# Clock-warming matmuls in the head loop of the second attention

A Trainium2 kernel in raw Bass, reviewed for correctness before it was run.

## The reference

~~~python
import numpy as np
import jax
import jax.numpy as jnp
def _softmax(x, axis=-1):
    return jax.nn.softmax(x, axis=axis)
def _gelu(x):
    return jax.nn.gelu(x, approximate=True)
def _silu(x):
    return jax.nn.silu(x)
def _sigmoid(x):
    return jax.nn.sigmoid(x)
def _layernorm(x, axis=-1, eps=1e-05):
    m = jnp.mean(x, axis=axis, keepdims=True)
    v = jnp.var(x, axis=axis, keepdims=True)
    return (x - m) / jnp.sqrt(v + eps)
def _scatter_add(tgt, idx, src, axis=0):
    return tgt.at[idx].add(src)
def _segment_sum(src, seg, n):
    return jax.ops.segment_sum(src, seg, n)
kernel_name = 'mk_macaron_d2_jaxref_r8_098385'
def setup_inputs(seed: int=0):
    np.random.seed(seed)
    _w = jnp.asarray
    def _L0_attn_setup():
        import jax, jax.numpy as jnp
        import numpy as np
        import math
        D = 32
        N = 256
        B = 8
        N_PLUS_1 = 256
        key = jax.random.key(seed)
        k1, k2, k3, k4, k5 = jax.random.split(key, 5)
        scale = 1.0 / math.sqrt(D)
        return {'Z_in': jax.random.normal(k1, (B, D + 1, N), dtype=jnp.float32), 'A_l': jax.random.normal(k2, (D, D), dtype=jnp.float32) * scale, 'r_l': jax.random.normal(k3, (1,), dtype=jnp.float32), 'B_l': jax.random.normal(k4, (D, D), dtype=jnp.float32) * scale, 'C_l': jax.random.normal(k5, (D, D), dtype=jnp.float32) * scale}
    _L0_attn_in = _L0_attn_setup()
    def _L0_ffn_setup():
        import jax, jax.numpy as jnp
        import numpy as np
        H = 256
        I = 1024
        MI = 128
        E = 8
        K = 2
        B, S = (2, 128)
        EPS = 1e-06
        ROOT = H ** (-0.5)
        def _rms(x, w=None, eps=EPS):
            ms = jnp.mean(x * x, axis=-1, keepdims=True) + eps
            y = x * jax.lax.rsqrt(ms)
            return y * w if w is not None else y
        def _gelu_tanh(x):
            return jax.nn.gelu(x, approximate=True)
        key = jax.random.key(seed)
        ks = jax.random.split(key, 10)
        s = 0.02
        return {'hidden_states': jax.random.normal(ks[0], (B, S, H), jnp.float32), 'rn_pre1': jnp.ones((H,), jnp.float32), 'rn_pre2': jnp.ones((H,), jnp.float32), 'rn_post1': jnp.ones((H,), jnp.float32), 'rn_post2': jnp.ones((H,), jnp.float32), 'rn_post': jnp.ones((H,), jnp.float32), 'w_gate': jax.random.normal(ks[1], (H, I), jnp.float32) * s, 'w_up': jax.random.normal(ks[2], (H, I), jnp.float32) * s, 'w_down': jax.random.normal(ks[3], (I, H), jnp.float32) * s, 'router_w': jax.random.normal(ks[4], (H, E), jnp.float32) * s, 'router_scale': jnp.ones((H,), jnp.float32), 'per_expert_scale': jnp.ones((E,), jnp.float32), 'we_gate': jax.random.normal(ks[5], (E, H, MI), jnp.float32) * s, 'we_up': jax.random.normal(ks[6], (E, H, MI), jnp.float32) * s, 'we_down': jax.random.normal(ks[7], (E, MI, H), jnp.float32) * s}
    _L0_ffn_in = _L0_ffn_setup()
    def _L1_attn_setup():
        import jax, jax.numpy as jnp
        import numpy as np
        HIDDEN = 256
        HEADS = 16
        HEAD_DIM = HIDDEN // HEADS
        KV_DIM = 128
        SLOPE = 0.0625
        def alibi_bias(seq_len):
            i = jnp.arange(seq_len)[:, None]
            j = jnp.arange(seq_len)[None, :]
            return jnp.where(j <= i, -SLOPE * (i - j).astype(jnp.float32), -jnp.inf)
        key = jax.random.key(seed)
        ks = jax.random.split(key, 6)
        B, S = (2, 256)
        s = 0.02
        return {'hidden_states': jax.random.normal(ks[0], (B, S, HIDDEN), jnp.float32), 'w_dkv': jax.random.normal(ks[1], (KV_DIM, HIDDEN), jnp.float32) * s, 'w_q': jax.random.normal(ks[2], (HIDDEN, HIDDEN), jnp.float32) * s, 'w_uk': jax.random.normal(ks[3], (HIDDEN, KV_DIM), jnp.float32) * s, 'w_uv': jax.random.normal(ks[4], (HIDDEN, KV_DIM), jnp.float32) * s, 'w_o': jax.random.normal(ks[5], (HIDDEN, HIDDEN), jnp.float32) * s}
    _L1_attn_in = _L1_attn_setup()
    def _L1_ffn_setup():
        import jax, jax.numpy as jnp
        import numpy as np
        TOP_K = 4
        key = jax.random.key(seed)
        k1, k2, k3, k4 = jax.random.split(key, 4)
        B, S, D, E, H, O = (4, 256, 256, 8, 128, 256)
        scale = 0.02
        return {'x': jax.random.normal(k1, (B, S, D), dtype=jnp.float32), 'wg': jax.random.normal(k2, (D, E), dtype=jnp.float32) * scale, 'w1': jax.random.normal(k3, (E, H, D), dtype=jnp.float32) * scale, 'w2': jax.random.normal(k4, (E, O, H), dtype=jnp.float32) * scale}
    _L1_ffn_in = _L1_ffn_setup()
    _d = {'L0_attn_Z_in': _L0_attn_in['Z_in'], 'L0_attn_A_l': _L0_attn_in['A_l'], 'L0_attn_r_l': _L0_attn_in['r_l'], 'L0_attn_B_l': _L0_attn_in['B_l'], 'L0_attn_C_l': _L0_attn_in['C_l'], 'L0_ffn_rn_pre1': _L0_ffn_in['rn_pre1'], 'L0_ffn_rn_pre2': _L0_ffn_in['rn_pre2'], 'L0_ffn_rn_post1': _L0_ffn_in['rn_post1'], 'L0_ffn_rn_post2': _L0_ffn_in['rn_post2'], 'L0_ffn_rn_post': _L0_ffn_in['rn_post'], 'L0_ffn_w_gate': _L0_ffn_in['w_gate'], 'L0_ffn_w_up': _L0_ffn_in['w_up'], 'L0_ffn_w_down': _L0_ffn_in['w_down'], 'L0_ffn_router_w': _L0_ffn_in['router_w'], 'L0_ffn_router_scale': _L0_ffn_in['router_scale'], 'L0_ffn_per_expert_scale': _L0_ffn_in['per_expert_scale'], 'L0_ffn_we_gate': _L0_ffn_in['we_gate'], 'L0_ffn_we_up': _L0_ffn_in['we_up'], 'L0_ffn_we_down': _L0_ffn_in['we_down'], 'L1_attn_w_dkv': _L1_attn_in['w_dkv'], 'L1_attn_w_q': _L1_attn_in['w_q'], 'L1_attn_w_uk': _L1_attn_in['w_uk'], 'L1_attn_w_uv': _L1_attn_in['w_uv'], 'L1_attn_w_o': _L1_attn_in['w_o'], 'L1_ffn_wg': _L1_ffn_in['wg'], 'L1_ffn_w1': _L1_ffn_in['w1'], 'L1_ffn_w2': _L1_ffn_in['w2']}
    _x0 = _d['L0_attn_Z_in']
    _d['L0_attn_Z_in'] = jax.random.normal(jax.random.fold_in(jax.random.key(seed), 1), (4, 256, 256), dtype=_x0.dtype)
    del _x0
    return _d
def reference(L0_attn_Z_in, L0_attn_A_l, L0_attn_r_l, L0_attn_B_l, L0_attn_C_l, L0_ffn_rn_pre1, L0_ffn_rn_pre2, L0_ffn_rn_post1, L0_ffn_rn_post2, L0_ffn_rn_post, L0_ffn_w_gate, L0_ffn_w_up, L0_ffn_w_down, L0_ffn_router_w, L0_ffn_router_scale, L0_ffn_per_expert_scale, L0_ffn_we_gate, L0_ffn_we_up, L0_ffn_we_down, L1_attn_w_dkv, L1_attn_w_q, L1_attn_w_uk, L1_attn_w_uv, L1_attn_w_o, L1_ffn_wg, L1_ffn_w1, L1_ffn_w2):
    def _L0_attn_ref(Z_in, A_l, r_l, B_l, C_l):
        import jax, jax.numpy as jnp
        import numpy as np
        import math
        D = 32
        N = 256
        B = 8
        N_PLUS_1 = 256
        X = Z_in[:, :D, :]
        Y = Z_in[:, D:, :]
        U = jnp.einsum('ij,bjn->bin', B_l, X)
        W = jnp.einsum('ij,bjn->bin', C_l, X)
        scores = jnp.einsum('bdn,bdm->bnm', U, W)
        att = jax.nn.relu(scores)
        att = att.at[:, N_PLUS_1 - 1, N_PLUS_1 - 1].set(0.0)
        X_att = jnp.einsum('bdn,bnm->bdm', X, att)
        X_out = X + jnp.einsum('ij,bjm->bim', A_l, X_att)
        Y_out = Y + r_l * jnp.einsum('bdn,bnm->bdm', Y, att)
        return jnp.concatenate([X_out, Y_out], axis=1)
    def _L0_ffn_ref(hidden_states, rn_pre1, rn_pre2, rn_post1, rn_post2, rn_post, w_gate, w_up, w_down, router_w, router_scale, per_expert_scale, we_gate, we_up, we_down):
        import jax, jax.numpy as jnp
        import numpy as np
        H = 256
        I = 1024
        MI = 128
        E = 8
        K = 2
        B, S = (2, 128)
        EPS = 1e-06
        ROOT = H ** (-0.5)
        def _rms(x, w=None, eps=EPS):
            ms = jnp.mean(x * x, axis=-1, keepdims=True) + eps
            y = x * jax.lax.rsqrt(ms)
            return y * w if w is not None else y
        def _gelu_tanh(x):
            return jax.nn.gelu(x, approximate=True)
        b, s, h = hidden_states.shape
        T = b * s
        dense_in = _rms(hidden_states, rn_pre1)
        dense_out = _gelu_tanh(dense_in @ w_gate) * (dense_in @ w_up) @ w_down
        dense_out = _rms(dense_out, rn_post1)
        x = hidden_states.reshape(T, h)
        xr = _rms(x) * router_scale * ROOT
        router_logits = xr @ router_w
        probs = jax.nn.softmax(router_logits, axis=-1)
        top_w, top_i = jax.lax.top_k(probs, K)
        top_w = top_w / jnp.sum(top_w, axis=-1, keepdims=True)
        top_w = top_w * per_expert_scale[top_i]
        aff = jnp.zeros((T, E), x.dtype).at[jnp.arange(T)[:, None], top_i].set(top_w)
        moe_in = _rms(hidden_states, rn_pre2).reshape(T, h)
        g = jnp.einsum('th,ehm->tem', moe_in, we_gate)
        u = jnp.einsum('th,ehm->tem', moe_in, we_up)
        eo = jnp.einsum('tem,emh->teh', _gelu_tanh(g) * u, we_down)
        moe_out = jnp.einsum('te,teh->th', aff, eo).reshape(b, s, h)
        moe_out = _rms(moe_out, rn_post2)
        return _rms(dense_out + moe_out, rn_post)
    def _L1_attn_ref(hidden_states, w_dkv, w_q, w_uk, w_uv, w_o):
        import jax, jax.numpy as jnp
        import numpy as np
        HIDDEN = 256
        HEADS = 16
        HEAD_DIM = HIDDEN // HEADS
        KV_DIM = 128
        SLOPE = 0.0625
        def alibi_bias(seq_len):
            i = jnp.arange(seq_len)[:, None]
            j = jnp.arange(seq_len)[None, :]
            return jnp.where(j <= i, -SLOPE * (i - j).astype(jnp.float32), -jnp.inf)
        B, S, _ = hidden_states.shape
        scale = HEAD_DIM ** (-0.5)
        c_kv = hidden_states @ w_dkv.T
        q = (hidden_states @ w_q.T).reshape(B, S, HEADS, HEAD_DIM)
        k = (c_kv @ w_uk.T).reshape(B, S, HEADS, HEAD_DIM)
        v = (c_kv @ w_uv.T).reshape(B, S, HEADS, HEAD_DIM)
        scores = jnp.einsum('bqhd,bkhd->bhqk', q, k) * scale
        scores = scores + alibi_bias(S)[None, None]
        attn = jax.nn.softmax(scores, axis=-1)
        out = jnp.einsum('bhqk,bkhd->bqhd', attn, v).reshape(B, S, HIDDEN)
        return out @ w_o.T
    def _L1_ffn_ref(x, wg, w1, w2):
        import jax, jax.numpy as jnp
        import numpy as np
        TOP_K = 4
        B, S, D = x.shape
        xt = x.reshape(B * S, D)
        gate = xt @ wg
        top_val, top_idx = jax.lax.top_k(gate, TOP_K)
        gs = jax.nn.softmax(top_val, axis=-1)
        gs_eff = jnp.ones_like(gs) + gs - jax.lax.stop_gradient(gs)
        h = jax.nn.relu(jnp.einsum('nd,ehd->neh', xt, w1))
        out_all = jnp.einsum('neh,eoh->neo', h, w2)
        out_k = jnp.take_along_axis(out_all, top_idx[:, :, None], axis=1)
        out = jnp.einsum('nk,nko->no', gs_eff, out_k)
        return out.reshape(B, S, -1)
    x = L0_attn_Z_in
    x = x + 0.5 * _L0_ffn_ref(_layernorm(x, axis=-1), L0_ffn_rn_pre1, L0_ffn_rn_pre2, L0_ffn_rn_post1, L0_ffn_rn_post2, L0_ffn_rn_post, L0_ffn_w_gate, L0_ffn_w_up, L0_ffn_w_down, L0_ffn_router_w, L0_ffn_router_scale, L0_ffn_per_expert_scale, L0_ffn_we_gate, L0_ffn_we_up, L0_ffn_we_down)
    x = x + _L0_attn_ref(_layernorm(x, axis=-1), L0_attn_A_l, L0_attn_r_l, L0_attn_B_l, L0_attn_C_l)
    x = x + 0.5 * _L0_ffn_ref(_layernorm(x, axis=-1), L0_ffn_rn_pre1, L0_ffn_rn_pre2, L0_ffn_rn_post1, L0_ffn_rn_post2, L0_ffn_rn_post, L0_ffn_w_gate, L0_ffn_w_up, L0_ffn_w_down, L0_ffn_router_w, L0_ffn_router_scale, L0_ffn_per_expert_scale, L0_ffn_we_gate, L0_ffn_we_up, L0_ffn_we_down)
    x = x + 0.5 * _L1_ffn_ref(_layernorm(x, axis=-1), L1_ffn_wg, L1_ffn_w1, L1_ffn_w2)
    x = x + _L1_attn_ref(_layernorm(x, axis=-1), L1_attn_w_dkv, L1_attn_w_q, L1_attn_w_uk, L1_attn_w_uv, L1_attn_w_o)
    x = x + 0.5 * _L1_ffn_ref(_layernorm(x, axis=-1), L1_ffn_wg, L1_ffn_w1, L1_ffn_w2)
    return x
_drawn_inputs = setup_inputs
def setup_inputs(seed=0):
    import zlib
    import numpy as np
    out = dict(_drawn_inputs(seed))
    spreads = {'L0_ffn_rn_pre1': (1.0, 0.2),
     'L0_ffn_rn_pre2': (1.0, 0.2),
     'L0_ffn_rn_post1': (1.0, 0.2),
     'L0_ffn_rn_post2': (1.0, 0.2),
     'L0_ffn_rn_post': (1.0, 0.2),
     'L0_ffn_router_scale': (1.0, 0.2),
     'L0_ffn_per_expert_scale': (1.0, 0.2)}
    factors = {'L1_attn_w_dkv': 8.0,
     'L1_attn_w_q': 8.0,
     'L1_attn_w_uk': 8.0,
     'L1_attn_w_uv': 8.0,
     'L1_attn_w_o': 8.0,
     'L1_ffn_wg': 8.0,
     'L1_ffn_w1': 8.0,
     'L1_ffn_w2': 8.0}
    for name, (base, spread) in spreads.items():
        noise = np.random.default_rng([zlib.crc32(name.encode()), seed]).standard_normal(out[name].shape)
        drawn = base * np.exp(spread * noise) if base else spread * noise
        out[name] = jnp.asarray(drawn.astype(out[name].dtype))
    for name, factor in factors.items():
        out[name] = (out[name] * factor).astype(out[name].dtype)
    return out
~~~

## The kernel before

This version passed the check below.

Parts that the change does not touch are left out, as marked.

~~~python
from collections import namedtuple
from contextlib import ExitStack
import concourse.bass as bass
from concourse import mybir
F32 = mybir.dt.float32
F32R = mybir.dt.float32r
U32 = mybir.dt.uint32
ALU = mybir.AluOpType
ACT = mybir.ActivationFunctionType
AX = mybir.AxisListType
P = 128
D = 256
TOKENS = 1024
TILES = TOKENS // P
BT = 4
BLK = BT * P
KC = D // P
E = 8
J0 = 8
U0 = J0 + E
U1 = E
LN_EPS = 1e-5
RMS_EPS = 1e-6
ROOT = float(D) ** -0.5
SA = 32
HEADS = 16
HD = D // HEADS
SLOT = 32
SEQ = 256
LAG = 2
STAGES = ["ffn0", "attn0", "ffn0", "ffn1", "attn1", "ffn1"]
NORMS = [(0, 0), (0, 1), (1, 0), (2, 0), (1, 1), (2, 1), (3, 0), (3, 1), (4, 0), (4, 1), (5, 0), (5, 1)]
HOSTED = (1, 2)
BY_ACT = 7
WA = 2 * D + 2 * P + D + D + 2 * D
W_Q, W_C, W_K, W_V, W_O = 0, 2 * D, 3 * D, 4 * D, 5 * D
PAIRS = HEADS // 2
PAIR = 2 * HD
K_ROWS = 3 * PAIR
ONE_COL = K_ROWS + 4
GROUP = 4
TURN = 7
SUM = 14
OUT_STEPS = (28, 30, 33, 35, 37, 39)
V_STEPS = (25, 41)
LN_STEPS = (57, 61)
Z_STEP = 66
HALF = PAIRS // 2
SLOTS = 16
STACKED = 16 * 9
HALVES = SLOTS // HALF
Stage = namedtuple("Stage", "s kind p gap k before after d0 d1")
FAR = 3.0e38
NA = 3
N_SETUP = 6
def program(nc, x_in, w0, w1, wr, pre, posts, att0, r0, ident_in, cap_in, iota_in, wa, rows_in, bias_in, split_out, out,
            stages=STAGES):
    with ExitStack() as ctx:
        def sb(name, shape, dt=F32):
            return ctx.enter_context(nc.sbuf_tensor(name, shape, dt))
        def sem(name):
            return ctx.enter_context(nc.semaphore(name))
        ps = ctx.enter_context(nc.psum_tensor("ps", [P, 8, 512], F32))
        x = sb("x", [P, TILES, D])
        z2 = sb("z", [P, 2, BT, D])
        zh = sb("zh", [P, KC, BLK], F32R)
        zl = sb("zl", [P, KC, BLK], F32R)
        w1_h = sb("w1_h", [P, E, 2 * D], F32R)
        w1_l = sb("w1_l", [P, E, 2 * D], F32R)
        NST = 2
        stage = sb("stage", [P, NST, 3 * D])
        stage1 = stage
        wr_raw = sb("wr_raw", [P, 2, KC, E])
        wr_h = sb("wr_h", [P, 2, KC, P], F32R)
        wr_l = sb("wr_l", [P, 2, KC, P], F32R)
        pre_c = sb("pre_c", [P, 3, KC])
        post_b = sb("post_b", [P, 3 * D + E])
        ident = sb("ident", [P, P])
        cap_c = sb("cap_c", [P, 1])
        iota_b = sb("iota_b", [P, BT * E])
        gel = sb("gel", [P, 2, BLK])
        act32 = sb("act32", [P, 2, BLK])
        ah = sb("ah", [P, NA, BLK], F32R)
        al = sb("al", [P, NA, BLK], F32R)
        macc = sb("macc", [P, BT, D])
        comb = sb("comb", [P, BT, D])
        tmp = sb("tmp", [P, BT, D])
        sq = sb("sq", [P, BT, D], mybir.dt.bfloat16)
        bn = sb("bn", [P, BT, 6])
        mv = sb("mv", [P, BT, 2])
        zs = sb("zs", [P, BT])
        mean_n = sb("mean_n", [P, BT])
        shift_z = sb("shift_z", [P, BT])
        zs_e = sb("zs_e", [P, BT])
        half = sb("half", [P, BT])
        ssq = sb("ssq", [P, 3, BT])
        ssq_e = sb("ssq_e", [P, 3, BT])
        rinv = sb("rinv", [P, 3, BT])
        small = sb("small", [SA, BLK])
        lgt = small[0:E, :]
        pxs = small[:, :].rearrange("p (s d) -> p s d", s=2)
        lg = sb("lg", [P, BT, E])
        mx = sb("mx", [P, BT, 8])
        mi = sb("mi", [P, BT, 8], U32)
        mif = sb("mif", [P, BT, 8])
        lsh = sb("lsh", [P, BT, E])
        lex = sb("lex", [P, BT, E])
        eq = sb("eq", [P, BT, E, 4])
        selm = sb("selm", [P, BT, E])
        em = sb("em", [P, BT, E])
        esum = sb("esum", [P, BT])
        erec = sb("erec", [P, BT])
        gs = sb("gs", [P, BT, E])
        gs1 = sb("gs1", [P, BT, E])
        aff = sb("aff", [P, 2, BT, E])
        a0 = sb("a0", [SA, 3 * SA])
        r0c = sb("r0c", [P, 1])
        m0 = sb("m0", [P, 2, P])
        pt = sb("pt", [SA, SA])
        mt = macc[:, :, :].rearrange("p (s c) d -> p s c d", c=2)
        att = comb[:, :, :].rearrange("p (s c) d -> p s c d", c=2)
        with ExitStack() as first:
            def sb0(name, shape, dt=F32R):
                return first.enter_context(nc.sbuf_tensor(name, shape, dt))
            w0u_h = sb0("w0u_h", [P, U0, KC, 2, P])
            w0u_l = sb0("w0u_l", [P, U0, KC, 2, P])
            w0d_h = sb0("w0d_h", [P, U0, D])
            w0d_l = sb0("w0d_l", [P, U0, D])
        wa_h = sb("wa_h", [P, WA], F32R)
        wa_l = sb("wa_l", [P, WA], F32R)
        bias = sb("bias", [P, 3 * P])
        ch = sb("ch", [P, BLK], F32R)
        cl = sb("cl", [P, BLK], F32R)
        qh = sb("qh", [P, 2, BLK], F32R)
        ql = sb("ql", [P, 2, BLK], F32R)
        kh, kl = ah, al
        qs = sb("qs", [P, SLOTS, SEQ], F32R)
        ks = sb("ks", [P, SLOTS, 2, SEQ], F32R)
        va = sb("va", [P, BT, HEADS, SLOT])
        pbt = sb("pbt", [P, 2, 4, 3 * P])
        shift = macc[:, :, :].rearrange("p t d -> p (t d)").rearrange("p (s c m) -> p s c m", s=2, c=4)
        wa_raw = va[:, :, :, :].rearrange("p t h s -> p (t h s)")[:, 0:WA]
        rows_raw = pbt[:, :, :, :].rearrange("p g j q -> p (g j q)")[K_ROWS:P, 0:2 * SEQ]
        ot = [b[:, :, :].rearrange("p s (g q) -> p (s g) q", q=SEQ) for b in (gel, act32)]
        on = comb[:, 0:2, :]
        oth, otl = [[t[:, i, :].rearrange("p (t c q) -> p t c q", t=2, c=KC) for t, i in ((a, 2), (a, 2), (a, 2), (q, 0))]
                    for a, q in ((ah, qh), (al, ql))]
        pad = sb("pad", [P, 2 * SEQ], F32R)
        mark = sb("mark", [P, 1])
        nmin = sb("nmin", [P, 2, 4, 2])
        rec = sb("rec", [P, 2, HEADS])
        x_in_s = [sem(f"x_loaded{b}") for b in range(3)]
        ident_s = sem("ident_loaded")
        pre_s = sem("pre_weights_loaded")
        const_s = sem("consts_loaded")
        stage_s = [sem(f"stage_loaded{i}") for i in range(NST)]
        out_s = sem("out_stored")
        x_half_s = sem("x_first_tiles_done")
        setup_pool = sem("setup_pool")
        wr_split = sem("router_split")
        w_hi = sem("weights_hi")
        w_lo = sem("weights_lo")
        bn_s = sem("ln_stats")
        mv_s = sem("ln_mean_var")
        zse_s = sem("ln_var_eps")
        zs_s = sem("ln_scale")
        mean_n_s = sem("ln_mean_negated")
        shift_z_s = sem("ln_shift")
        z_s = sem("z_ready")
        zt_s = sem("zt_ready")
        zh_s = sem("zh_ready")
        zl_s = sem("zl_ready")
        gu_s = sem("gate_up_ready")
        gelu_s = sem("gelu_ready")
        prod_s = sem("prod_ready")
        ah_s = sem("act_hi_ready")
        al_s = sem("act_lo_ready")
        down_s = sem("down_ready")
        acc_s = sem("moe_accumulated")
        h1_s = sem("hidden1_ready")
        ah1_s = sem("hidden1_hi_ready")
        al1_s = sem("hidden1_lo_ready")
        down1_s = sem("down1_ready")
        lgt_ps_s = sem("logits_t_in_psum")
        lgt_s = sem("logits_t_ready")
        lg_ps_s = sem("logits_in_psum")
        tk = sem("topk_steps")
        lsh_s = sem("logits_shifted")
        lex_s = sem("logits_exp")
        dsq_s = sem("dense_squares")
        msq_s = sem("moe_squares")
        csq_s = sem("sum_squares")
        rms_e_s = sem("rms_eps_added")
        rd_s = sem("dense_rms_ready")
        rm_s = sem("moe_rms_ready")
        rc_s = sem("sum_rms_ready")
        dn_s = sem("dense_normed")
        mn_s = sem("moe_normed")
        comb_s = sem("sum_ready")
        fin_s = sem("ffn_out_ready")
        x_s = [sem(f"x_done{b}") for b in range(2)]
        a0_set = sem("attn0_setup")
        pt_ps_s = sem("attn0_bc_in_psum")
        mt_ps_s = sem("attn0_mt_in_psum")
        px_ps_s = sem("attn0_px_in_psum")
        mt_s = sem("attn0_mt")
        px_s = sem("attn0_px")
        sc_ps_s = sem("attn0_scores_in_psum")
        att_s = sem("attn0_relu")
        attz_s = sem("attn0_corner")
        xz_s = sem("attn0_xz")
        o0_s = sem("attn0_out_in_psum")
        upd_s = sem("attn0_updated")
        wa_s = sem("attn1_weights_loaded")
        sel_in_s = sem("attn1_consts_loaded")
        zero_s = sem("k_stacks_zeroed")
        written_s = [[sem(f"{kind}_written{m}") for m in range(2)] for kind in "qk"]
        rows_s = sem("k_rows_rounded")
        pad_zero_s = sem("zeros_ready")
        pad_s = sem("k_rows_spread")
        stack_s = [sem(f"stacks_loaded{i}") for i in range(HALVES)]
        zth_ps = sem("half_zt_ready")
        zhh_s = sem("half_zh_ready")
        zlh_s = sem("half_zl_ready")
        wah_s = sem("attn1_weights_hi")
        wal_s = sem("attn1_weights_lo")
        q_ps = sem("q_in_psum")
        qh_s = sem("q_hi")
        ql_s = sem("q_lo")
        c_ps = sem("ckv_in_psum")
        ch_s = sem("ckv_hi")
# ... lines 232 to 289 left out
        WL = 4
        TK = 11
        PV_BANK = 5
        MISC_BANK, OUT_BANK = 6, 7
# ... lines 294 to 299 left out
        def v_bank(n):
            return OUT_BANK if n >= 2 else 2 + n
        def head(hd):
            return hd // 2 % SLOTS, hd % 2
# ... lines 304 to 308 left out
        def out_bank(n, t):
            return PV_BANK if t and n == 3 else OUT_BANK
        @block.sync
        def _(sp):
# ... lines 313 to 320 left out
            def write(b, m, kind):
                hi, lo, hi_s, lo_s = ((qh, ql, qh_s, ql_s), (kh, kl, kh_s, kl_s))[kind]
                sp.wait_ge(hi_s, 2 * b + m + 1)
                sp.wait_ge(lo_s, 2 * b + m + 1)
# ... lines 325 to 386 left out
        def _(pool):
# ... lines 388 to 424 left out
            def hidden_lo(st, b):
                for c in range(U1):
# ... lines 427 to 444 left out
                    if st.k + b == 1 and c >= U1 - WL and "attn1" in stages:
                        i = c - (U1 - WL)
                        cols = slice(i * WA // WL, (i + 1) * WA // WL)
                        if i == 0:
                            pool.wait_ge(wah_s, 1)
                        nc.gpsimd.tensor_tensor(wa_l[:, cols], wa_raw[:, cols], wa_h[:, cols].bitcast(F32),
                                                ALU.subtract).then_inc(wal_s, 1)
            def mask(hd):
# ... lines 453 to 485 left out
        def _(pe):
# ... lines 487 to 490 left out
            def transposes(p):
                pe.wait_ge(z_s, p + 1)
                if p == attn1_p + 1:
                    for done in (qh_s, ql_s):
                        pe.wait_ge(done, 2)
                    for done in (kh_s, kl_s):
                        pe.wait_ge(done, 1)
                if p == 0:
                    pe.wait_ge(ident_s, 16)
                for kc in range(KC):
                    for t in range(BT):
                        mm = pe.transpose(ps[:, kc, t * P:(t + 1) * P], z2[:, NORMS[p][1], t, kc * P:(kc + 1) * P],
                                          ident[:, :])
                    mm.then_inc(zt_s, 1)
            def logits_t(which, bank, first):
                if first:
                    pe.wait_ge(wr_split, 1)
                for kc in range(KC):
                    mm = split3(ps[:, bank, :], wr_h[:, which, kc, :], wr_l[:, which, kc, :],
                                zh[:, kc, :], zl[:, kc, :], kc == 0, kc == KC - 1)
                mm.then_inc(lgt_ps_s, 1)
            def logits(bank, n):
                pe.wait_ge(lgt_s, n + 1)
                for t in range(BT):
                    mm = pe.transpose(ps[:, bank, t * E:(t + 1) * E], lgt[:, t * P:(t + 1) * P], ident[0:E, 0:E])
                mm.then_inc(lg_ps_s, 1)
            def left_downs(st, b):
                if before(st, b) == "ffn0":
                    for i in (LAG, 1):
                        down0(units(st, b, "ffn0") - i)
                if before(st, b) == "ffn1":
                    for i in (LAG, 1):
                        down1(units(st, b, "ffn1") - i)
            def block_start(st, b):
                if before(st, b) == "ffn0":
                    pe.wait_ge(prod_s, units(st, b, "ffn0") - 1)
                if before(st, b) == "ffn1":
                    pe.wait_ge(ah1_s, units(st, b, "ffn1"))
                if before(st, b) != "attn1":
                    transposes(norm(st, b))
                left_downs(st, b)
            def split_ready(p):
                pe.wait_ge(zh_s, KC * zt_count(p))
                pe.wait_ge(zl_s, KC * zt_count(p))
            def ffn0(st):
                k = st.k
                for b in range(2):
                    for c in range(U0):
                        n, fb = U0 * (k + b) + c, k + b
                        if c == 0:
                            block_start(st, b)
                            split_ready(norm(st, b))
                        if fb == 0:
                            pe.wait_ge(w_hi, c + 1)
                            pe.wait_ge(w_lo, c + 1)
                        if n >= 2:
                            pe.wait_ge(prod_s, n - 1)
                        for g in range(2):
                            for kc in range(KC):
                                mm = split3(ps[:, 2 * (n % 2) + g, :], w0u_h[:, c, kc, g, :], w0u_l[:, c, kc, g, :],
                                            zh[:, kc, :], zl[:, kc, :], kc == 0, kc == KC - 1)
                        mm.then_inc(gu_s, 1)
                        if c == 1:
                            if fb:
                                pe.wait_ge(acc_s, E * fb - 1)
                            logits_t(0, 6, fb == 0)
                        if fb == 0 and c == 1:
                            pe.wait_ge(const_s, 16 * N_SETUP)
                            pe.matmul(ps[0:SA, 7, 0:SA], a0[:, 2 * SA:3 * SA], a0[:, SA:2 * SA], start=True, stop=True)\
                              .then_inc(pt_ps_s, 1)
                        if c == 3:
                            logits(6, routed["ffn0", fb])
                        a = hosted(fb)
                        if a is not None and c == 9:
                            attn0_out(a, 1)
                        if c >= LAG:
                            down0(n - LAG)
                        if a is not None and c == 6:
                            attn0_mt(a, 0)
                            attn0_px(a)
                        if a is not None and c == 7:
                            attn0_mt(a, 1)
                            attn0_scores(a, 0)
                        if a is not None and c == 8:
                            attn0_scores(a, 1)
                            attn0_out(a, 0)
            def down0(n):
                fb, c = divmod(n, U0)
                pe.wait_ge(ah_s, n + 1)
                pe.wait_ge(al_s, n + 1)
                if c == 0 and fb:
                    pe.wait_ge(acc_s, E * fb)
                if c == J0 and fb == 0 and "attn0" in stages:
                    pe.wait_ge(a0_set, 3)
                if c == J0:
                    pe.wait_ge(tk, TK * routed["ffn0", fb] + 1)
                    if hosted(fb) is not None:
                        pe.wait_ge(x_s[hosted(fb)], 2)
                if c == J0 + 1:
                    pe.wait_ge(dn_s, fb + 1)
                if c >= J0 + 2:
                    pe.wait_ge(acc_s, E * fb + c - J0 - 1)
                base = 4 if c < J0 or (c - J0) % 2 else 6
                for t in range(BT):
                    o = ps[:, base + t // 2, (t % 2) * D:(t % 2 + 1) * D]
                    start = (c == 0 and t % 2 == 0) if c < J0 else True
                    mm = split3(o, ah[:, n % NA, t * P:(t + 1) * P], al[:, n % NA, t * P:(t + 1) * P],
                                w0d_h[:, c, :], w0d_l[:, c, :], start, c >= J0 - 1, skip_group_check=c < J0)
                mm.then_inc(down_s, 1)
            def ffn1(st):
                k = st.k
                for b in range(2):
                    for c in range(U1):
                        n, fb = U1 * (k + b) + c, k + b
                        last_out = before(st, b) == "attn1"
                        if c == 0:
                            block_start(st, b)
                            if last_out:
                                out_back(3, 0)
                                out_back(3, 1)
                            split_ready(norm(st, b))
                            if before(st, b) == "ffn0":
                                pe.wait_ge(prod_s, U0 * f0)
                            if fb:
                                pe.wait_ge(tk, TK * routed["ffn1", fb - 1] + 1)
                            logits_t(1, 3, not f0)
                            if last_out:
                                out_turn(3, 0)
                                out_turn(3, 1)
                        if c == 1 and last_out:
                            out_project(3, 0)
                            out_project(3, 1)
                        if fb == 0:
                            pe.wait_ge(w_hi, U0 + c + 1)
                            pe.wait_ge(w_lo, U0 + c + 1)
                        if n >= 3:
                            pe.wait_ge(ah1_s, n - 2)
                        for kc in range(KC):
                            mm = split3(ps[:, n % 3, :], w1_h[:, c, kc * P:(kc + 1) * P], w1_l[:, c, kc * P:(kc + 1) * P],
                                        zh[:, kc, :], zl[:, kc, :], kc == 0, kc == KC - 1)
                        mm.then_inc(h1_s, 1)
                        if c == 1:
                            logits(3, routed["ffn1", fb])
                        if c >= LAG:
                            down1(n - LAG)
            def down1(n):
                c, slot = n % U1, (U0 * f0 + n) % NA
                pe.wait_ge(al1_s, n + 1)
                if f0 or n >= 2:
                    pe.wait_ge(acc_s, E * f0 + n - 1)
                if "attn1" in stages and n == U1 * 2:
                    pe.wait_ge(yt_s, 8)
                for t in range(BT):
                    mm = split3(ps[:, 6 - 2 * (n % 2) + t // 2, (t % 2) * D:(t % 2 + 1) * D],
                                ah[:, slot, t * P:(t + 1) * P], al[:, slot, t * P:(t + 1) * P],
                                w1_h[:, c, D:], w1_l[:, c, D:], True, True)
                mm.then_inc(down1_s, 1)
            def attn1(st):
                p = st.p
                block_start(st, 0)
                pe.wait_ge(wal_s, WL)
                split_ready(p)
                project_c(0)
                project_q(0, 0)
                project_q(0, 1)
                project_k(0, 0)
                pe.wait_ge(acc_s, E * f0 + U1 * st.d1 - 1)
                project_k(0, 1)
                transposes(p + 1)
                project_v(0)
                project_v(1)
                split_ready(p + 1)
                project_c(1)
                project_q(1, 0)
                for s in range(4 * HEADS + SUM):
                    if s < 4 * HEADS:
                        scores(s)
                    if s == 1:
                        project_k(1, 0)
                    if s == 3:
                        project_q(1, 1)
                    if s == 5:
                        project_k(1, 1)
                    if TURN <= s < 4 * HEADS + TURN:
                        scores_t(s - TURN)
                    if s % GROUP == 1 and GROUP < s < 4 * HEADS + GROUP:
                        shift_turn(s // GROUP - 1)
                    if s >= SUM and (s - SUM) % GROUP == 0:
                        for c in range(2):
                            pv((s - SUM) // GROUP, c)
                    for n in range(3):
                        if s - HEADS * n in OUT_STEPS:
                            i = OUT_STEPS.index(s - HEADS * n)
                            (out_back, out_turn, out_project)[i % 3](n, i // 3)
                    if s in V_STEPS:
                        project_v(2 + V_STEPS.index(s))
                    if s == Z_STEP and st.after:
                        pe.wait_ge(sm_s, 4 * HEADS)
                        transposes(p + 2)
                if st.after != "ffn1":
                    for step in (out_back, out_turn, out_project):
                        step(3, 0)
                        step(3, 1)
            def project_q(b, m):
                if b and m == 0:
                    pe.wait_ge(v_s, 2)
                for kc in range(KC):
                    w = W_Q + kc * D + m * P
                    mm = split3(ps[:, q_bank(b, m), :], wa_h[:, w:w + P], wa_l[:, w:w + P], zh[:, kc, :], zl[:, kc, :],
                                kc == 0, kc == KC - 1)
                mm.then_inc(q_ps, 1)
            def project_c(b):
                if b:
                    pe.wait_ge(v_s, 1)
                for kc in range(KC):
                    w = W_C + kc * P
                    mm = split3(ps[:, c_bank(b), :], wa_h[:, w:w + P], wa_l[:, w:w + P], zh[:, kc, :], zl[:, kc, :],
                                kc == 0, kc == KC - 1)
                mm.then_inc(c_ps, 1)
            def project_k(b, m):
                pe.wait_ge(ch_s, b + 1)
                pe.wait_ge(cl_s, b + 1)
                if b and m == 0:
                    pe.wait_ge(kh_s, 2)
                    pe.wait_ge(kl_s, 2)
                w = W_K + m * P
                split3(ps[:, k_bank(b, m), :], wa_h[:, w:w + P], wa_l[:, w:w + P], ch[:, :], cl[:, :], True, True)\
                    .then_inc(k_ps, 1)
            def project_v(n):
                if n == 1:
                    pe.wait_ge(qh_s, 1)
                    pe.wait_ge(ql_s, 1)
                elif n == 2:
                    pe.wait_ge(qh_s, 4)
                    pe.wait_ge(ql_s, 4)
                elif n == 3:
                    pe.wait_ge(yt_s, 2)
                for i in range(2):
                    t = 2 * (n % 2) + i
                    mm = split3(ps[:, v_bank(n), i * D:(i + 1) * D], ch[:, t * P:(t + 1) * P],
                                cl[:, t * P:(t + 1) * P], wa_h[:, W_V:W_V + D], wa_l[:, W_V:W_V + D], True, True)
                mm.then_inc(v_ps, 1)
            def scores(hd):
                gp, e = divmod(hd, 2)
                slot, k_both = gp % SLOTS, ks[0:K_ROWS, gp % SLOTS, :, :]
                both, *second = pair_scores(gp)
                if e == 0:
                    if gp % HALF == 0:
                        h = gp // HALF
                        pe.wait_ge(stack_s[h % HALVES], STACKED * (h // HALVES + 1))
                    if gp == 0:
                        for done in (kh_s, kl_s):
                            pe.wait_ge(done, 2)
                    if gp >= 2:
                        pe.wait_ge(sm_s, 2 * gp - 3)
                    pe.matmul(both, qs[0:K_ROWS, slot, 0:P], k_both[:, :, 0:P], start=True, stop=True)
                elif gp:
                    pe.wait_ge(sm_s, 2 * gp)
                pe.matmul(second[e], qs[0:K_ROWS, slot, P:SEQ], k_both[:, e, :], start=True, stop=True).then_inc(s_ps, 1)
            def shift_turn(g):
                if g == 0:
                    pe.wait_ge(shz_s, 2)
                    pe.wait_ge(ch_s, 2)
                    pe.wait_ge(cl_s, 2)
                    pe.wait_ge(acc_s, E * f0 + U1 * blocks_before_attn1)
                pe.wait_ge(shl_s, g + 1)
                if g:
                    pe.wait_ge(sht_s, g)
                for i in range(4):
                    mm = pe.transpose(ps[:, 2, i * P:(i + 1) * P], shift[:, g % 2, i, :], ident[:, :])
                mm.then_inc(sht_ps, 1)
            def scores_t(hd):
                slot, e = head(hd)
                bank = turned_bank(hd)
                if hd == 0:
                    pe.wait_ge(pad_s, 16)
                    pe.wait_ge(qh_s, 3)
                    pe.wait_ge(ql_s, 3)
                if hd == 1:
                    pe.wait_ge(kh_s, 3)
                    pe.wait_ge(kl_s, 3)
                pe.wait_ge(sht_s, hd // GROUP + 1)
                if hd >= 2:
                    pe.wait_ge(exp_s, hd - 1)
                pe.matmul(ps[:, bank, 0:P], ks[:, slot, e, P:SEQ], qs[:, slot, P:SEQ],
                          start=True, stop=True)
                pe.matmul(ps[:, bank, P:3 * P], ks[:, slot, e, 0:P], qs[:, slot, :],
                          start=True, stop=True).then_inc(t_ps, 1)
            def pv(g, c):
                n, gi = divmod(g, 4)
                if c == 0:
                    pe.wait_ge(cap_s, GROUP * (g + 1))
                    if g == 0:
                        pe.wait_ge(kh_s, 4)
                        pe.wait_ge(kl_s, 4)
                    if gi == 0:
                        pe.wait_ge(v_s, n + 1)
                    if g:
                        pe.wait_ge(ot_s, g)
                for j in range(4):
                    o = ps[SLOT * j:SLOT * (j + 1), PV_BANK, g % 2 * SEQ + c * P:(g % 2 + 1) * SEQ]
                    mm = pe.matmul(o, va[:, 2 * (n % 2) + c, 4 * gi + j, :],
                                   pbt[:, g % 2, j, P * (1 - c):P * (3 - 2 * c)], start=c == 0, stop=c == 1,
                                   skip_group_check=True, tile_position=(0, SLOT * j))
                if c == 1:
                    mm.then_inc(pv_ps, 1)
            def out_back(n, t):
                pe.wait_ge(ot_s, 4 * (n + 1))
                if t == 0 and n < 2:
                    pe.wait_ge(v_s, 3 + n)
                if n == 3:
                    pe.wait_ge(yt_s, 2 * n)
                elif 2 * n + t:
                    pe.wait_ge(yt_s, 2 * n + t)
                for g in range(4):
                    mm = pe.transpose(ps[:, out_bank(n, t), g * P:(g + 1) * P], ot[n % 2][:, g, t * P:(t + 1) * P],
                                      ident[:, :])
                mm.then_inc(ob_ps, 1)
            def out_turn(n, t):
                pe.wait_ge(on_s, 2 * n + t + 1)
                for kc in range(KC):
                    mm = pe.transpose(ps[:, out_bank(n, t), kc * P:(kc + 1) * P], on[:, t, kc * P:(kc + 1) * P],
                                      ident[:, :])
                mm.then_inc(o2_ps, 1)
            def out_project(n, t):
                pe.wait_ge(oth_s, 2 * n + t + 1)
                pe.wait_ge(otl_s, 2 * n + t + 1)
                for kc in range(KC):
                    w = W_O + kc * D
                    mm = split3(ps[:, out_bank(n, t), 0:D], oth[n][:, t, kc, :], otl[n][:, t, kc, :],
                                wa_h[:, w:w + D], wa_l[:, w:w + D], kc == 0, kc == KC - 1)
                mm.then_inc(y_ps, 1)
            def attn0_mt(a, i):
                z = z2[:, a, :, :]
                if i == 0:
                    pe.wait_ge(z_s, NORMS.index((1, a)) + 1)
                    pe.wait_ge(a0_set, 3)
                else:
                    pe.wait_ge(mt_s, 2 * a + 1)
                for c in range(2):
                    for t in range(2):
                        mm = pe.matmul(ps[:, 7, c * D + t * P:c * D + (t + 1) * P],
                                       z[:, 2 * i + t, c * P:(c + 1) * P], m0[:, t, :], start=True, stop=True)
                mm.then_inc(mt_ps_s, 1)
            def attn0_px(a):
                pe.wait_ge(tk, TK * routed["ffn0", HOSTED[a]] + 1)
                for i in range(2):
                    mm = pe.matmul(ps[0:SA, 6, i * D:(i + 1) * D], pt[:, :], z2[0:SA, a, 2 * i, :], start=True, stop=True)
                mm.then_inc(px_ps_s, 1)
            def attn0_scores(a, i):
                pe.wait_ge(px_s, a + 1)
                if i:
                    pe.wait_ge(mt_s, 2 * a + 2)
                for c in range(2):
                    mm = pe.matmul(ps[:, 6 + i, c * D:(c + 1) * D], z2[0:SA, a, 2 * i, c * P:(c + 1) * P],
                                   pxs[:, i, :], start=True, stop=True)
                mm.then_inc(sc_ps_s, 1)
            def attn0_out(a, i):
                pe.wait_ge(mt_s, 2 * a + i + 1)
                pe.wait_ge(att_s, 2 * a + i + 1)
                pe.wait_ge(attz_s, 2 * a + i + 1)
                for dt in range(2):
                    for c in range(2):
                        mm = pe.matmul(ps[:, 6 + i, dt * D:(dt + 1) * D], mt[:, i, c, dt * P:(dt + 1) * P],
# ... lines 855 to 861 left out
        def _(act):
# ... lines 863 to 882 left out
            def z_hi(p):
                for kc in range(KC):
                    act.wait_ge(zt_s, KC * (zt_count(p) - 1) + kc + 1)
                    nc.scalar.activation(zh[:, kc, :], ps[:, kc, :], ACT.Copy).then_inc(zh_s, 1)
            def squares(i, src, wait, before, done):
                act.wait_ge(*wait)
# ... lines 889 to 952 left out
            def ffn1(st):
                p, k = st.p, st.k
                for b in range(2):
                    for c in range(U1):
# ... lines 957 to 984 left out
                        if fb == 1 and c == 2 and "attn1" in stages:
                            act.wait_ge(wa_s, 16)
                            nc.scalar.activation(wa_h[:, :], wa_raw, ACT.Copy).then_inc(wah_s, 1)
                        if fb == 1 and c == 4 and "attn1" in stages:
                            act.wait_ge(sel_in_s, 32)
                            nc.scalar.activation(pad[K_ROWS:P, :], rows_raw, ACT.Copy).then_inc(rows_s, 1)
            def q_hi(b, m):
                act.wait_ge(q_ps, 2 * b + m + 1)
                if b:
                    act.wait_ge(written_s[0][m], 32)
                nc.scalar.activation(qh[:, m, :], ps[:, q_bank(b, m), :], ACT.Copy, scale=-(HD ** -0.5)).then_inc(qh_s, 1)
            def c_hi(b):
                act.wait_ge(c_ps, b + 1)
# ... lines 998 to 1089 left out
        def _(dve):
            steps = {"tk": 0}
            step = sem("setup_dve")
            V = nc.vector
# ... lines 1094 to 1150 left out
            def z_lo(p):
                for kc in range(KC):
                    dve.wait_ge(zh_s, KC * (zt_count(p) - 1) + kc + 1)
                    V.tensor_tensor(zl[:, kc, :], ps[:, kc, :], zh[:, kc, :].bitcast(F32), ALU.subtract).then_inc(zl_s, 1)
            def tstep(i):
                i.then_inc(tk, 1)
# ... lines 1157 to 1408 left out
            def q_lo(b, m):
                dve.wait_ge(qh_s, 2 * b + m + 1)
                if b:
                    dve.wait_ge(written_s[0][m], 32)
                V.scalar_tensor_tensor(ql[:, m, :], ps[:, q_bank(b, m), :], -(HD ** -0.5), qh[:, m, :].bitcast(F32),
                                       ALU.mult, ALU.subtract).then_inc(ql_s, 1)
            def c_lo(b):
                dve.wait_ge(ch_s, b + 1)
# ... lines 1417 to 1549 left out
def kernel(**inputs):
# ... lines 1551 to 1579 left out
    arrays = {
        "x": a["L0_attn_Z_in"].reshape(TOKENS, D), "w0": w0, "w1": w1, "wr": wr, "pre": pre, "posts": posts,
        "att0": att0, "r0": a["L0_attn_r_l"], "ident": np.eye(P, dtype=np.float32), "cap": cap,
        "iota": np.tile(np.arange(E, dtype=np.float32), BT), "wa": wa,
# ... lines 1584 to 1587 left out
    args = [nc.dram_tensor(f"in_{k}_dram", v.shape, mybir.dt.from_np(v.dtype), kind="ExternalInput").ap()
            for k, v in arrays.items()]
    out = nc.dram_tensor("out_dram", (TOKENS, D), F32, kind="ExternalOutput").ap()
    split_out = nc.dram_tensor("split_out", (2, 2, 2, D, BLK), F32, kind="Internal").ap()
# ... lines 1592 to 1595 left out
~~~

## The change

Early in the head loop of `attn1`, TensorE has little work while the first softmax chain fills. The change adds `WARM_STEPS = (6, 12)` and issues two extra float32r matmuls at each of those six steps, so the array stays busy and its clock is less likely to be throttled. Their products go to `OUT_BANK`, which holds nothing needed between the last query projection and the third value projection. They are discarded, and the waits on `qh_s` and `ql_s` keep them from overwriting a projection that is still being read.

~~~diff
--- before.py
+++ after.py
@@ -44,8 +44,9 @@
 OUT_STEPS = (28, 30, 33, 35, 37, 39)
 V_STEPS = (25, 41)
 LN_STEPS = (57, 61)
 Z_STEP = 66
+WARM_STEPS = (6, 12)
 HALF = PAIRS // 2
 SLOTS = 16
 STACKED = 16 * 9
 HALVES = SLOTS // HALF
@@ -670,8 +671,13 @@
                     if s == 3:
                         project_q(1, 1)
                     if s == 5:
                         project_k(1, 1)
+                    if WARM_STEPS[0] <= s < WARM_STEPS[1]:
+                        pe.wait_ge(qh_s, 4)
+                        pe.wait_ge(ql_s, 4)
+                        for kc in range(KC):
+                            pe.matmul(ps[:, OUT_BANK, :], wa_h[:, 0:P], zh[:, kc, :], start=True, stop=True)
                     if TURN <= s < 4 * HEADS + TURN:
                         scores_t(s - TURN)
                     if s % GROUP == 1 and GROUP < s < 4 * HEADS + GROUP:
                         shift_turn(s // GROUP - 1)
~~~

## The check

The check is the build for the chip, then a run in the instruction-level simulator with its race detector on. The run must end, and the outputs must be finite and agree with the reference within bounds. The ways it can end:

A. it passes
B. a data race: two accesses to the same memory (SBUF, PSUM or DRAM) that nothing orders, a PSUM bank conflict among them
C. a semaphore race: a wait that different increments can meet, or an increment or clear that is not ordered with a wait and can change what the wait sees
D. deadlock or hang: instructions wait on each other for ever, whether the build finds the cycle, the simulator stops, or the run times out
E. NaN or inf turns up in an output or on the way
F. wrong values: finite, but they differ from the reference by more than the check allows
G. a read of memory that was never written or still holds another tile's data, or an access out of bounds
H. the build refuses the kernel: no space, an operand or instruction that the hardware rules do not allow, or a check of the builder such as low-precision accumulation
I. the chip stops the program with an error

## The review, before the run

The new code runs for s = 6 to 11. It issues 12 matmuls that write all of PSUM bank 7 and read `wa_h[:, 0:P]` and `zh`. It adds two waits per step and no increment.

**Bank 7, earlier users.** The bank functions are not shown, so the map has to be inferred from waits.
- `project_v(1)` goes to bank 3 and waits for `qh_s` 1, so q(0,0) is in bank 3.
- `project_q(1, 0)` waits for `v_s` 2, so it also uses bank 3.
- `scores_t(1)` waits for `kh_s` 3, which puts k(1,0) in a turned bank.
- `pv` at g = 0 waits for `kh_s` 4 before writing `PV_BANK`, which puts k(1,1) in bank 5.
- `project_v(2)` goes to `OUT_BANK` and waits for `qh_s` 4 and `ql_s` 4, so q(1,1) is in bank 7.

The added `pe.wait_ge(qh_s, 4)` and `pe.wait_ge(ql_s, 4)` are the same pair. They cover both readers of that bank, ScalarE in `q_hi` and VectorE in `q_lo`. The preceding FFN's down products in banks 6 and 7 were cleared before `project_k(0, 1)` by its `acc_s` wait.

**Bank 7, later users.** The next writer is `project_v(2)` at s = 25, on the same engine. `out_back(0, 0)` follows at s = 28. No engine reads the bank between s = 6 and s = 25. The Trainium skill's PSUM page makes a collision a matter of two engines in one bank and quadrant, or of TensorE writes from different row tiles of one tiling mode; only TensorE is there, and its stationary operands all start at partition 0.

**Other score banks.** A pair needs 256 columns for `both` and 256 for each `second`, so two pairs need at most 1,536 columns, or three banks. Banks 0, 1 and `MISC_BANK` fit that. Bank 2 holds the shift turns.

**Accumulation bits.** Each matmul has `start=True, stop=True`, so no group stays open. `project_v(2)` starts its own groups.

**Operands.**
- `wa_h` is complete, since `attn1` waits for `wal_s` and the low parts are computed from the high parts.
- `zh` holds block 1 after `split_ready(p + 1)`.
- Its next write is `z_hi(p + 2)`, which needs `zt_s` from the transposes at s = 66. Those follow the new reads in TensorE order, as they already do for `project_q(1, 1)`.
- None of the buffer views shown aliases `zh`.

**Shapes and dtypes.** A 128 by 128 float32r stationary operand and a 128 by 512 moving operand write 512 fp32 columns, exactly one bank. `project_q` uses the same operands.

**Semaphore counts.** `q_hi` and `q_lo` run once for each (b, m), so both semaphores reach exactly 4. Repeating the wait at six steps is harmless.

**Deadlock, the least trusted place.** The wait for 4 used to come first at s = 25; it now comes at s = 6. `project_q(1, 1)` is issued at s = 3, so `q_ps` reaches 4 in time. `q_hi(1, 1)` and `q_lo(1, 1)` also wait for `written_s[0][1]` 32. That store needs `qh_s` and `ql_s` only at 2, which `transposes(p + 1)` already required.

The remaining risk is program order on ScalarE and VectorE, which is not shown. Before blocking, TensorE has issued `scores(0)` to `scores(6)`, `project_k(1, 1)` and `shift_turn(0)`. A hang needs `q_hi(1, 1)` placed after `exp(0)`, which needs `scores_t(0)` at s = 7, or `q_lo(1, 1)` placed after the reduction of head 7.

The projections go out at s = 1, 3 and 5, and `pv` needs k(1,1) by s = 14. That suggests evacuation in issue order, before the first exponential becomes ready. It is likely but not proved by a visible line.

**Numerics.** The products are never read, and `project_v(2)` overwrites the bank.

Chances: A 77%, B 5%, C 1%, D 12%, E 0.5%, F 2%, G 1%, H 1%, I 0.5%.

Forecast: A.

## The result

The version passed the check. It also gave the right result on a Trainium2 chip.

## An earlier try

An earlier version of this change failed with a data race:

~~~text
PsumBankConflict: PSUM bank conflict (core 0): PE WRITE(ps) and the earlier Activation READ(ps) both use PSUM bank 7, partitions 0-31, and nothing orders them: the earlier instruction is Activation instruction #333 and engine PE is only synchronized with Activation instructions through #332. Two engines may not access one 2048-byte PSUM bank within the same 32-partition quadrant at the same time, reads included and whether or not their bytes overlap (here partitions 0-127 on Activation and 0-127 on PE): the bank is one single-ported RAM per partition and the hardware does not arbitrate. On trn2 the NEFF runs to completion and NRT reports TRAINIUM_NC_ERROR_TYPE_PSUM_COLLISION (NRT_EXEC_COMPLETED_WITH_ERR, code 1004), a colliding read can return corrupted data and a colliding Activation or DVE write is mostly dropped; measured for every pairing of a PE write, an Activation read or write and a DVE read or write in one block, clean across quadrants and across banks. Order the two with a semaphore wait, or put them on different banks. (neuron-cc's scheduler fences such pairs, in a pass concourse does not run; Tile serializes the accesses to each PSUM bank.)
[cut]
~~~

From that version to this one:

~~~diff
--- before.py
+++ after.py
@@ -667,20 +667,20 @@
                     if s < 4 * HEADS:
                         scores(s)
                     if s == 1:
                         project_k(1, 0)
                     if s == 3:
                         project_q(1, 1)
                     if s == 5:
                         project_k(1, 1)
                     if WARM_STEPS[0] <= s < WARM_STEPS[1]:
-                        pe.wait_ge(qh_s, 3)
-                        pe.wait_ge(ql_s, 3)
+                        pe.wait_ge(qh_s, 4)
+                        pe.wait_ge(ql_s, 4)
                         for kc in range(KC):
                             pe.matmul(ps[:, OUT_BANK, :], wa_h[:, 0:P], zh[:, kc, :], start=True, stop=True)
                     if TURN <= s < 4 * HEADS + TURN:
                         scores_t(s - TURN)
                     if s % GROUP == 1 and GROUP < s < 4 * HEADS + GROUP:
                         shift_turn(s // GROUP - 1)
                     if s >= SUM and (s - SUM) % GROUP == 0:
                         for c in range(2):
                             pv((s - SUM) // GROUP, c)
~~~

## Which parts matter

Each of these was run through the same check:

- the change without its part at lines 674 to 674 (from `if TURN <= s < 4 * HEADS + TURN:`) of the kernel before: passed the check

## Why

The change adds twelve matmuls (six steps, `KC` = 2 each) that write all of bank 7 and whose products are never read. It holds if bank 7 is free from s = 6 to s = 11, if the operands stay intact, and if the new waits can be met.

**The last reader of bank 7 before the new writes.** The earlier try decides this point. With `pe.wait_ge(qh_s, 3)` and `pe.wait_ge(ql_s, 3)` the check stopped on a `PsumBankConflict`. A TensorE write to bank 7 was not ordered after "Activation instruction #333", and TensorE was synchronised only "through #332".

Raising both counts to 4 is the only difference between the two versions, and it cures the conflict. `q_hi(b, m)` waits for `q_ps` at `2 * b + m + 1` and increments `qh_s` once per call. The fourth increment therefore belongs to (1, 1), which is `project_q(1, 1)`, issued at s = 3. The failed version waited only for (1, 0).

The same map shows in `project_v`. For n = 2 it waits for `qh_s` and `ql_s` at 4, and `return OUT_BANK if n >= 2 else 2 + n` sends it to the same bank. The lines of `q_bank` are left out, so this is an inference, but the repair fits it exactly.

**VectorE's read.** `q_lo(1, 1)` also reads `ps[:, q_bank(b, m), :]`, and `pe.wait_ge(ql_s, 4)` orders it. `q_lo` itself waits for `qh_s` at `2 * b + m + 1`, so `ql_s` at 4 implies `qh_s` at 4. Keeping 4 on one wait and 3 on the other was not run.

**The next user.** `V_STEPS = (25, 41)` puts `project_v(2)` at s = 25, on the same engine. It overwrites with `True, True`. `OUT_STEPS` starts at 28. A warm step after s = 25 would write over a value projection that may not yet be evacuated (not run).

**Operands.** `wa_h` is complete before the head loop, because `attn1` waits for `wal_s` at `WL`. `zh` is next written by `z_hi` for norm p + 2, which needs `zt_s` from the transposes at `Z_STEP = 66`. Those come after the new matmuls in TensorE's program order.

**The wait can be met.** TensorE is the waiter at s = 6. The projection behind the fourth increment stands earlier in its own code, under `if s == 3:`. By the lines of `write` that are printed, the write-out of block 0 that `written_s[0][m]` counts needs `qh_s` and `ql_s` only up to 2.

Starting `WARM_STEPS` at 2 or lower would reverse that order. TensorE would wait at s = 2 or sooner for an evacuation whose projection it issues only at s = 3, and would never reach it (not run).

**Groups.** Each new matmul has `start=True, stop=True`, so no accumulation stays open.

**What the evidence does not settle.** The run without the new block at line 674 passes. That shows only that the constant alone does nothing and that the block is not needed for correct results. The order of work on ScalarE and VectorE around `q_hi(1, 1)` and `q_lo(1, 1)` is left out. The pass shows that it lets the waits through, but not by what margin. No run shown measures whether the extra matmuls keep the clock up or save time.

## On a chip

The version gave the right result on a Trainium2 chip, which agrees with the simulator pass for the inputs run. The Trainium skill's PSUM page says the hardware does not arbitrate a bank collision, so on the chip, too, it is the waits for 4 that keep the new writes off the reads of q(1,1); the one on `ql_s` implies the other. Whether the extra matmuls change the array clock is shown by nothing above.

## The review in hindsight

The forecast was right. The deciding step was to place q(1,1) in bank 7 by reading `project_v(2)` backwards: it writes `OUT_BANK` and waits for `qh_s` and `ql_s` at 4, so the review concluded that the added waits "are the same pair". The earlier try confirms that count, since a wait for 3 left a ScalarE read of bank 7 unordered.

The largest doubt, 12% on a deadlock, was put on ScalarE and VectorE program order, which is left out above. The review named two placements that would hang and why the issue order at s = 1, 3 and 5 speaks against them. Its "A hang needs" was too narrow: a placement behind any other work that depends on later TensorE instructions, such as the evacuation of `shift_turn(1)` issued at s = 9, would hang as well.

There is another small inaccuracy. "The bank functions are not shown" is too broad, because `v_bank` and `out_bank` are printed. `v_bank` gives bank 3 for n = 1 and `OUT_BANK` for n = 2 directly. Only `q_bank`, `k_bank`, `c_bank`, `turned_bank` and the score banks had to be inferred. Nothing in the conclusion depended on it.

## What to carry to other kernels

When filler work is added to an idle PSUM bank, find the last access to that bank by each other engine and count its semaphore increment exactly; a count one too low left the bank in use here and failed as a conflict, although the filler's result was never read. The next existing writer of the bank is a useful witness, because its waits may name the readers it must follow; it can also lean on waits earlier in its engine's code, as `project_v(0)`, which has no wait of its own, does here. After moving such a wait earlier, check that the instruction behind the awaited increment still stands before the wait in the waiting engine's own code.
